# A change to a kernel

A Trainium2 kernel in Tile. Each change is traced through the code before it is run; then its result is given, and at the end why.

## The inputs

From the reference program:

~~~python
kernel_name = 'mk_adj_seq_d2_adj_256_1d97db'
~~~

The reference program's inputs, by name, type and shape:

~~~text
x: float32 [64, 256, 256]
adj: int32 [64, 256, 256]
L0_gnn_Wq: float32 [256, 256]
L0_gnn_bq: float32 [256]
L0_gnn_Wk: float32 [256, 256]
L0_gnn_bk: float32 [256]
L0_gnn_Wv: float32 [4, 256, 256]
L0_gnn_bv: float32 [4, 256]
L0_gnn_Wo: float32 [256, 256]
L0_gnn_bo: float32 [256]
L0_gnn_W1: float32 [256, 1024]
L0_gnn_b1: float32 [1024]
L0_gnn_W2: float32 [1024, 256]
L0_gnn_b2: float32 [256]
L0_gnn_g1: float32 [256]
L0_gnn_beta1: float32 [256]
L0_gnn_g2: float32 [256]
L0_gnn_beta2: float32 [256]
L1_gnn_W1: float32 [256, 256]
L1_gnn_a1: float32 [512, 1]
L1_gnn_W2: float32 [256, 256]
L1_gnn_a2: float32 [512, 1]
L1_gnn_w_ff1: float32 [256, 1024]
L1_gnn_b_ff1: float32 [1024]
L1_gnn_w_ff2: float32 [1024, 256]
L1_gnn_b_ff2: float32 [256]
L1_gnn_g_ln1: float32 [256]
L1_gnn_b_ln1: float32 [256]
L1_gnn_g_ln2: float32 [256]
L1_gnn_b_ln2: float32 [256]
~~~

## The kernel

This version passes the check below.

~~~python
import math
from contextlib import ExitStack
import concourse.bass as bass
import concourse.tile as tile
from concourse import mybir
from concourse.masks import make_identity
from concourse._compat import with_exitstack
F32 = mybir.dt.float32
I32 = mybir.dt.int32
U8 = mybir.dt.uint8
BF16 = mybir.dt.bfloat16
AF = mybir.ActivationFunctionType
ALU = mybir.AluOpType
AX = mybir.AxisListType
P = 128
EPS = 1e-5
ALPHA = 0.2
NEG = -9000000000000000.0
def _row(ap, n):
    return bass.AP(tensor=ap.tensor, offset=ap.offset, ap=[[0, P], [1, n]])
def _col(ap, n):
    return bass.AP(tensor=ap.tensor, offset=ap.offset, ap=[[1, P], [P, n // P]])
@with_exitstack
def kernel_body(
    ctx: ExitStack,
    tc: tile.TileContext,
    x, adj,
    Wq, bq, Wk, bk, Wv, bv, Wo, bo, W1, b1, W2, b2, g1, beta1, g2, beta2,
    gW1, ga1, gW2, ga2, w_ff1, b_ff1, w_ff2, b_ff2, g_ln1, b_ln1, g_ln2, b_ln2,
    out,
):
    nc = tc.nc
    B, N, D = x.shape
    R = Wv.shape[0]
    FF = W1.shape[1]
    H = 8
    DH = D // H
    KD = D // P
    KF = FF // P
    C = N // P
    HQ = P // DH
    EX = D + 4
    PERIOD = 60.0
    assert (N, D, R, FF, DH, C, HQ) == (256, 256, 4, 1024, 32, 2, 4)
    const = ctx.enter_context(tc.tile_pool(name="const", bufs=1))
    fp = ctx.enter_context(tc.tile_pool(name="front", bufs=2))
    ap = ctx.enter_context(tc.tile_pool(name="attn", bufs=2))
    bp = ctx.enter_context(tc.tile_pool(name="dense", bufs=2))
    small = ctx.enter_context(tc.tile_pool(name="small", bufs=6))
    ps_mm = ctx.enter_context(tc.tile_pool(name="ps_mm", bufs=3, space=bass.MemoryType.PSUM))
    ps_s = ctx.enter_context(tc.tile_pool(name="ps_s", bufs=1, space=bass.MemoryType.PSUM))
    ps_o = ctx.enter_context(tc.tile_pool(name="ps_o", bufs=1, space=bass.MemoryType.PSUM))
    def mm_tile(shape, name, dt=F32):
        return ps_mm.tile(shape, dt, tag="mm", name=name)
    def bc(t, shape):
        return t[:, None, :].to_broadcast(shape)
    ident = const.tile([P, P], F32, name="ident")
    make_identity(nc, ident)
    ident_h = const.tile([P, P], BF16, name="ident_h")
    nc.vector.tensor_copy(ident_h, ident)
    nhalf = const.tile([P, 2], F32, name="nhalf")
    nc.vector.memset(nhalf, -0.5)
    negc = const.tile([P, 1], F32, name="negc")
    nc.vector.memset(negc, NEG)
    def weight(w, name):
        k, n = w.shape[0] // P, w.shape[1]
        t = const.tile([P, k, n], F32, name=name)
        nc.scalar.dma_start(t, w.rearrange("(k p) n -> p k n", p=P))
        return t
    def rowvec(v, n, name):
        t = const.tile([P, n], F32, name=name)
        nc.scalar.dma_start(t, _row(v, n))
        return t
    def colvec(v, n, name):
        t = const.tile([P, n // P], F32, name=name)
        nc.scalar.dma_start(t, _col(v, n))
        return t
    def load_front(g):
        xin = fp.tile([P, C, D], F32, tag="xin", name=f"xin{g}")
        nc.sync.dma_start(xin, x[g].rearrange("(c p) d -> p c d", p=P))
        adi = fp.tile([P, C, N], I32, tag="adi", name=f"adi{g}")
        nc.sync.dma_start(adi, adj[g].rearrange("(c p) d -> p c d", p=P))
        return xin, adi
    loaded = {0: load_front(0)}
    wq, wk = weight(Wq, "wq"), weight(Wk, "wk")
    bq_c, bk_c = colvec(bq, D, "bq_c"), colvec(bk, D, "bk_c")
    scale = 1.0 / math.sqrt(DH)
    bqs_c = const.tile([P, KD], F32, name="bqs_c")
    nc.vector.tensor_scalar(bqs_c, bq_c, scale, None, op0=ALU.mult)
    wv = const.tile([P, KD, KD, R, P], F32, name="wv")
    for k in range(KD):
        for m in range(KD):
            nc.scalar.dma_start(
                wv[:, k, m], Wv[:, k * P:(k + 1) * P, m * P:(m + 1) * P].rearrange("r p n -> p r n"))
    bv_r = const.tile([P, KD, R, P], F32, name="bv_r")
    for m in range(KD):
        nc.scalar.dma_start(
            bv_r[:, m], bass.AP(tensor=bv.tensor, offset=bv.offset + m * P, ap=[[0, P], [D, R], [1, P]]))
    wo, bo_r = weight(Wo, "wo"), rowvec(bo, D, "bo_r")
    g1_r, be1_r = rowvec(g1, D, "g1_r"), rowvec(beta1, D, "be1_r")
    w1, b1_c = weight(W1, "w1"), colvec(b1, FF, "b1_c")
    w2, b2_r = weight(W2, "w2"), rowvec(b2, D, "b2_r")
    g2_r, be2_r = rowvec(g2, D, "g2_r"), rowvec(beta2, D, "be2_r")
    gw1 = bp.tile([P, KD, D], F32, tag="sT", name="gw1", bufs=3)
    nc.scalar.dma_start(gw1, gW1.rearrange("(k p) n -> p k n", p=P))
    gx = const.tile([P, KD, EX], F32, name="gx")
    nc.scalar.dma_start(gx[:, :, :D], gW2.rearrange("(k p) n -> p k n", p=P))
    a2c = const.tile([P, KD, 2], F32, name="a2c")
    for a, t, first in ((ga2, a2c, 0), (ga1, gx, D + 2)):
        for i, half in enumerate((1, 0)):
            nc.scalar.dma_start(
                t[:, :, first + i:first + i + 1],
                bass.AP(tensor=a.tensor, offset=a.offset + half * D, ap=[[1, P], [P, KD], [1, 1]]),
            )
    gext = const.tile([P, KD, EX], F32, name="gext")
    gl1_r, bl1_r = rowvec(g_ln1, D, "gl1_r"), rowvec(b_ln1, D, "bl1_r")
    f1, bf1_c = weight(w_ff1, "f1"), colvec(b_ff1, FF, "bf1_c")
    f2, bf2_r = weight(w_ff2, "f2"), rowvec(b_ff2, D, "bf2_r")
    gl2_r, bl2_r = rowvec(g_ln2, D, "gl2_r"), rowvec(b_ln2, D, "bl2_r")
    def gat_weights():
        def transposed(w, name):
            pt = mm_tile([P, KD, D], f"{name}_ps")
            for k in range(KD):
                for f in range(KD):
                    nc.tensor.transpose(pt[:, f, k * P:(k + 1) * P], w[:, k, f * P:(f + 1) * P], ident)
            t = bp.tile([P, KD, D], F32, tag="sT", name=name, bufs=3)
            nc.vector.tensor_copy(t, pt)
            return t
        w2T = transposed(gx, "gw2T")
        pu = mm_tile([P, KD, 2], "gu_ps")
        for k in range(KD):
            for f in range(KD):
                nc.tensor.matmul(pu[:, k, :], w2T[:, f, k * P:(k + 1) * P], a2c[:, f, :],
                                 start=(f == 0), stop=(f == KD - 1))
        nc.vector.tensor_copy(gx[:, :, D:D + 2], pu)
        w1T = transposed(gw1, "gw1T")
        for k in range(KD):
            p = mm_tile([P, EX], f"gext_ps{k}")
            for f in range(KD):
                nc.tensor.matmul(p, w1T[:, f, k * P:(k + 1) * P], gx[:, f, :],
                                 start=(f == 0), stop=(f == KD - 1))
            nc.vector.tensor_copy(gext[:, k, :], p)
    plan = []
    def at(t, f, *args):
        plan.append((t, len(plan), f, args))
    def by_feature(src, name, pool, tag, bufs):
        t = pool.tile([P, KD, N], F32, tag=tag, name=name, bufs=bufs)
        p = mm_tile([P, KD, N], f"{name}_ps")
        for k in range(KD):
            for c in range(C):
                nc.tensor.transpose(p[:, k, c * P:(c + 1) * P], src[:, c, k * P:(k + 1) * P], ident)
        nc.scalar.copy(t, p)
        return t
    class Norm:
        def __init__(self, gain, shift, name):
            self.gain, self.shift, self.name = gain, shift, name
        def stats(self, y):
            self.y, name = y, self.name
            st = small.tile([P, C, 6], F32, tag="st", name=f"st_{name}")
            self.mv = small.tile([P, C, 2], F32, tag="mv", name=f"mv_{name}")
            for c in range(C):
                nc.vector.bn_stats(st[:, c, :], y[:, c, :])
                nc.vector.bn_aggr(self.mv[:, c, :], st[:, c, :])
            self.ve = small.tile([P, C], F32, tag="ve", name=f"ve_{name}")
            nc.vector.tensor_scalar(self.ve, self.mv[:, :, 1], EPS, None, op0=ALU.add)
        def root(self):
            self.rs = small.tile([P, C], F32, tag="rs", name=f"rs_{self.name}")
            nc.gpsimd.tensor_tensor(self.rs, self.ve, nhalf, ALU.pow)
        def apply(self):
            for c in range(C):
                yc = self.y[:, c, :]
                nc.vector.scalar_tensor_tensor(yc, yc, self.mv[:, c, 0:1], self.gain,
                                               op0=ALU.subtract, op1=ALU.mult)
                nc.vector.scalar_tensor_tensor(yc, yc, self.rs[:, c:c + 1], self.shift,
                                               op0=ALU.mult, op1=ALU.add)
    class Ffn:
        def __init__(self, wa, ba, func, wb, row, name):
            self.wa, self.ba, self.func, self.wb, self.row, self.name = wa, ba, func, wb, row, name
        def begin(self, src):
            self.sT = by_feature(src, f"{self.name}_T", bp, "sT", 3)
            self.r = bp.tile([P, C, D], F32, tag="res", name=f"{self.name}_res", bufs=4)
            nc.gpsimd.tensor_tensor(self.r, src, bc(self.row, [P, C, D]), ALU.add)
        def up(self, f0):
            if f0 == 0:
                self.h = bp.tile([P, KF, N], F32, tag="ff", name=f"{self.name}_h")
            p = mm_tile([P, 2, N], f"{self.name}_ps{f0}")
            for f in range(f0, f0 + 2):
                for k in range(KD):
                    nc.tensor.matmul(p[:, f - f0, :], self.wa[:, k, f * P:(f + 1) * P], self.sT[:, k, :],
                                     start=(k == 0), stop=(k == KD - 1))
            for f in range(f0, f0 + 2):
                nc.scalar.activation(self.h[:, f, :], p[:, f - f0, :], self.func, bias=self.ba[:, f:f + 1])
        def down(self, c, f0):
            if (c, f0) == (0, 0):
                self.p = ps_o.tile([P, C, D], F32, tag="po", name=f"{self.name}_po")
            for f in range(f0, f0 + 2):
                nc.tensor.matmul(self.p[:, c, :], self.h[:, f, c * P:(c + 1) * P], self.wb[:, f, :],
                                 start=(f == 0), stop=(f == KF - 1))
        def end(self):
            nc.vector.tensor_tensor(self.r, self.p, self.r, ALU.add)
    class Graph:
        def __init__(self, g):
            self.g = g
        def load(self):
            if self.g not in loaded:
                loaded[self.g] = load_front(self.g)
        def x_by_feature(self):
            xin, adi = loaded.pop(self.g)
            self.adb = fp.tile([P, C, N], BF16, tag="adb", name=f"adb{self.g}")
            nc.gpsimd.tensor_copy(self.adb, adi)
            self.xT = by_feature(xin, f"xT{self.g}", fp, "xT", 2)
        def adj_transposed(self):
            p = mm_tile([P, C, N], f"aT_ps{self.g}", BF16)
            for jc in range(C):
                for ic in range(C):
                    nc.tensor.transpose(p[:, jc, ic * P:(ic + 1) * P],
                                        self.adb[:, ic, jc * P:(jc + 1) * P], ident_h)
            self.adT = fp.tile([P, C, N], BF16, tag="adT", name=f"adT{self.g}")
            nc.scalar.copy(self.adT, p)
        def mask(self, r):
            g = self.g
            if r == 0:
                self.rel = fp.tile([P, R - 1, C, N], U8, tag="rel", name=f"rel{g}", bufs=3)
                self.rel_l = fp.tile([P, C, N], BF16, tag="rell", name=f"rell{g}", bufs=3)
                self.no = fp.tile([P, C, N], U8, tag="no", name=f"no{g}", bufs=4)
            if r == R:
                nc.gpsimd.tensor_scalar(self.no, self.adT, 0.0, None, op0=ALU.is_le)
            else:
                nc.gpsimd.tensor_scalar(self.rel[:, r] if r < R - 1 else self.rel_l, self.adT, float(r), None,
                                        op0=ALU.is_equal)
        def queries_keys(self, m):
            g = self.g
            if m == 0:
                self.qT = fp.tile([P, KD, N], F32, tag="qT", name=f"qT{g}")
                self.kT = fp.tile([P, KD, N], F32, tag="kT", name=f"kT{g}")
            p = mm_tile([P, 2, N], f"qk_ps{g}_{m}")
            for i, w in enumerate((wq, wk)):
                for k in range(KD):
                    nc.tensor.matmul(p[:, i, :], w[:, k, m * P:(m + 1) * P], self.xT[:, k, :],
                                     start=(k == 0), stop=(k == KD - 1))
            for i, (t, s, bias) in enumerate(((self.qT, scale, bqs_c), (self.kT, 1.0, bk_c))):
                nc.scalar.activation(t[:, m, :], p[:, i, :], AF.Identity, bias=bias[:, m:m + 1], scale=s)
        def values(self, m, jc):
            if jc == 0:
                self.v = ap.tile([P, C, R, P], F32, tag="v", name=f"v{self.g}_{m}")
            p = mm_tile([P, R * P], f"v_ps{self.g}_{m}_{jc}")
            for k in range(KD):
                nc.tensor.matmul(p, self.xT[:, k, jc * P:(jc + 1) * P],
                                 wv[:, k, m].rearrange("p r n -> p (r n)"),
                                 start=(k == 0), stop=(k == KD - 1))
            nc.vector.tensor_tensor(self.v[:, jc].rearrange("p r n -> p (r n)"), p,
                                    bv_r[:, m].rearrange("p r n -> p (r n)"), ALU.add)
        def scores(self, m):
            self.s4 = ps_s.tile([P, HQ, C * N], F32, tag="s", name=f"s{self.g}_{m}")
            for ic in range(C):
                for h in range(HQ):
                    hp = slice(h * DH, (h + 1) * DH)
                    nc.tensor.matmul(self.s4[:, h, ic * N:(ic + 1) * N], self.qT[hp, m, ic * P:(ic + 1) * P],
                                     self.kT[hp, m, :], start=True, stop=True)
            self.nmax, self.e, self.den, self.rden, self.es, self.pm, self.pm_l = ([None] * HQ for _ in range(7))
        def maximum(self, m, h):
            self.nmax[h] = small.tile([P, C], F32, tag="nmax", name=f"nmax{self.g}_{m}_{h}")
            nc.vector.tensor_reduce(self.nmax[h], self.s4[:, h].rearrange("p (c n) -> p c n", c=C), AX.X,
                                    ALU.max, negate=True)
        def exponential(self, m, h):
            n = f"{self.g}_{m}_{h}"
            self.e[h] = e = ap.tile([P, C, N], F32, tag="e", name=f"e{n}", bufs=4)
            self.den[h] = small.tile([P, C], F32, tag="den", name=f"den{n}")
            for ic in range(C):
                nc.scalar.activation(e[:, ic, :], self.s4[:, h, ic * N:(ic + 1) * N], AF.Exp,
                                     bias=self.nmax[h][:, ic:ic + 1], accum_out=self.den[h][:, ic:ic + 1])
        def reciprocal(self, m, h):
            self.rden[h] = small.tile([P, C], F32, tag="rden", name=f"rden{self.g}_{m}_{h}")
            nc.vector.reciprocal(self.rden[h], self.den[h])
        def normalise(self, m, h):
            e = self.e[h]
            for ic in range(C):
                nc.gpsimd.tensor_scalar(e[:, ic, :], e[:, ic, :], self.rden[h][:, ic:ic + 1], 1.0,
                                        op0=ALU.mult, op1=ALU.mult)
        def transposed(self, m, h):
            for jc in range(C):
                for ic in range(C):
                    nc.tensor.transpose(self.s4[:, h, jc * N + ic * P:jc * N + (ic + 1) * P],
                                        self.e[h][:, ic, jc * P:(jc + 1) * P], ident)
        def masked(self, m, h):
            n = f"{self.g}_{m}_{h}"
            self.es[h] = ap.tile([P, C * N], F32, tag="es", name=f"es{n}")
            nc.scalar.copy(self.es[h], self.s4[:, h])
            self.pm[h] = ap.tile([P, R - 1, C * N], F32, tag="pm", name=f"pm{n}", bufs=4)
            nc.vector.tensor_tensor(self.pm[h], self.rel.rearrange("p r c n -> p r (c n)"),
                                    bc(self.s4[:, h], [P, R - 1, C * N]), ALU.mult)
        def masked_last(self, m, h):
            self.pm_l[h] = ap.tile([P, C * N], F32, tag="pm3", name=f"pm3{self.g}_{m}_{h}", bufs=4)
            nc.gpsimd.tensor_tensor(self.pm_l[h], self.rel_l.rearrange("p c n -> p (c n)"), self.es[h], ALU.mult)
        def heads_out(self, m, rs):
            if rs[0] == 0:
                self.po = mm_tile([P, N], f"po{self.g}_{m}")
            for r in rs:
                for jc in range(C):
                    js = slice(jc * N, (jc + 1) * N)
                    for h in range(HQ):
                        hp = slice(h * DH, (h + 1) * DH)
                        w = self.pm[h][:, r, js] if r < R - 1 else self.pm_l[h][:, js]
                        nc.tensor.matmul(self.po[hp, :], self.v[:, jc, r, hp], w,
                                         start=(r == 0 and jc == 0), stop=(r == R - 1 and jc == C - 1))
            if rs[-1] == R - 1:
                if m == 0:
                    self.oT = ap.tile([P, KD, N], F32, tag="oT", name=f"oT{self.g}")
                nc.scalar.copy(self.oT[:, m, :], self.po)
        def load_residual(self):
            self.y = bp.tile([P, C, D], F32, tag="y", name=f"y{self.g}")
            nc.sync.dma_start(self.y, x[self.g].rearrange("(c p) d -> p c d", p=P))
        def residual_bias(self):
            nc.gpsimd.tensor_tensor(self.y, self.y, bc(bo_r, [P, C, D]), ALU.add)
        def out_product(self):
            p = mm_tile([P, C, D], f"wo_ps{self.g}")
            for c in range(C):
                for m in range(KD):
                    nc.tensor.matmul(p[:, c, :], self.oT[:, m, c * P:(c + 1) * P], wo[:, m, :],
                                     start=(m == 0), stop=(m == KD - 1))
            nc.vector.tensor_tensor(self.y, p, self.y, ALU.add)
        def gat_first(self):
            self.hT = by_feature(self.ffa.r, f"hT{self.g}", bp, "sT", 3)
        def gat_product(self):
            self.w = bp.tile([P, C, EX], F32, tag="wh", name=f"ga{self.g}_wh", bufs=3)
            for c in range(C):
                p = mm_tile([P, EX], f"ga{self.g}_wps{c}")
                for k in range(KD):
                    nc.tensor.matmul(p, self.hT[:, k, c * P:(c + 1) * P], gext[:, k, :],
                                     start=(k == 0), stop=(k == KD - 1))
                nc.scalar.copy(self.w[:, c, :], p)
        def gat_scores(self, right, left, name):
            w = self.w
            pi = mm_tile([P, N], f"{name}_ips")
            for c in range(C):
                nc.tensor.transpose(pi[:, c * P:(c + 1) * P], w[:, c, left:left + 1].to_broadcast([P, P]), ident)
            self.z = bp.tile([P, C, N], F32, tag="z", name=f"{name}_z", bufs=3)
            for c in range(C):
                nc.scalar.activation(self.z[:, c, :], pi, AF.Identity, bias=w[:, c, right:right + 1])
        def gat_mask(self, name):
            z = self.z
            nc.vector.scalar_tensor_tensor(z, z, ALPHA, z, op0=ALU.mult, op1=ALU.max)
            nc.vector.copy_predicated(z, self.no, negc[:, :, None].to_broadcast([P, C, N]))
            self.gmax = small.tile([P, C], F32, tag="gmax", name=f"{name}_max")
            nc.vector.tensor_reduce(self.gmax, z, AX.X, ALU.max, negate=True)
        def gat_exponential(self, name):
            self.gden = small.tile([P, C], F32, tag="gden", name=f"{name}_den")
            for c in range(C):
                nc.scalar.activation(self.z[:, c, :], self.z[:, c, :], AF.Exp, bias=self.gmax[:, c:c + 1],
                                     accum_out=self.gden[:, c:c + 1])
        def gat_divide(self, left, name):
            rden = small.tile([P, C], F32, tag="grden", name=f"{name}_rden")
            nc.vector.reciprocal(rden, self.gden)
            for c in range(C):
                nc.vector.tensor_scalar(self.w[:, c, :left], self.w[:, c, :left], rden[:, c:c + 1], None,
                                        op0=ALU.mult)
        def gat_second(self):
            wb = bp.tile([P, C, EX], F32, tag="wh", name=f"gb{self.g}_wh", bufs=3)
            for ic in range(C):
                p = mm_tile([P, D + 2], f"h1_ps{self.g}_{ic}")
                for jc in range(C):
                    nc.tensor.matmul(p, self.z[:, jc, ic * P:(ic + 1) * P], self.w[:, jc, :D + 2],
                                     start=(jc == 0), stop=(jc == C - 1))
                nc.scalar.copy(wb[:, ic, :D + 2], p)
            self.w = wb
        def gat_out(self):
            p = mm_tile([P, C, D], f"h2_ps{self.g}")
            for ic in range(C):
                for jc in range(C):
                    nc.tensor.matmul(p[:, ic, :], self.z[:, jc, ic * P:(ic + 1) * P], self.w[:, jc, :D],
                                     start=(jc == 0), stop=(jc == C - 1))
            nc.vector.tensor_tensor(self.ffa.r, p, self.ffa.r, ALU.add)
        def store(self):
            nc.sync.dma_start(out[self.g].rearrange("(c p) d -> p c d", p=P), self.ffb.r)
        def timetable(self):
            g = self.g
            t0 = g * PERIOD
            def to(t, f, *args):
                at(t0 + t, f, *args)
            def norm(t, src, gain, shift, name):
                n = Norm(gain, shift, name)
                to(t, lambda: n.stats(src()))
                to(t + 1.5, n.root)
                to(t + 3.5, n.apply)
            def ffn(t_begin, t, f, src):
                to(t_begin, lambda: f.begin(src()))
                for i in range(KF // 2):
                    to(t + 3.75 * i, f.up, 2 * i)
                for i in range(KF):
                    to(t + 15.0 + 1.875 * i, f.down, i // 4, 2 * (i % 4))
                to(t + 30.0, f.end)
            to(-20.0, self.load)
            to(14.0, self.x_by_feature)
            to(17.0, self.adj_transposed)
            to(20.0, self.queries_keys, 0)
            to(24.0, self.queries_keys, 1)
            for r in range(R + 1):
                to(29.0 + 2.0 * r, self.mask, r)
            for m in range(KD):
                s = 38.0 + 30.0 * m
                to(s, self.scores, m)
                to(s + 2.0, self.values, m, 0)
                to(s + 14.0, self.values, m, 1)
                for h in range(HQ):
                    to(s + 1.5 + 0.9 * h, self.maximum, m, h)
                    to(s + 2.5 + 1.6 * h, self.exponential, m, h)
                    to(s + 4.2 + 1.6 * h, self.reciprocal, m, h)
                    to(s + 4.6 + 1.6 * h, self.normalise, m, h)
                    to(s + 8.0 + 3.0 * h, self.transposed, m, h)
                    to(s + 8.7 + 3.0 * h, self.masked, m, h)
                    to(s + 9.5 + 3.0 * h, self.masked_last, m, h)
                to(s + 22.0, self.heads_out, m, (0, 1))
                to(s + 24.0, self.heads_out, m, (2, 3))
            to(70.0, self.load_residual)
            to(85.0, self.residual_bias)
            to(95.0, self.out_product)
            norm(97.0, lambda: self.y, g1_r, be1_r, f"x1_{g}")
            self.ffa = Ffn(w1, b1_c, AF.Gelu, w2, b2_r, f"ffa{g}")
            ffn(106.0, 109.0, self.ffa, lambda: self.y)
            norm(139.2, lambda: self.ffa.r, g2_r, be2_r, f"x2_{g}")
            to(146.0, self.gat_first)
            to(147.5, self.gat_product)
            for t, left, name in ((150.0, D + 3, f"ga{g}"), (161.0, D + 1, f"gb{g}")):
                to(t, self.gat_scores, left - 1, left, name)
                to(t + 1.3, self.gat_mask, name)
                to(t + 4.0, self.gat_exponential, name)
                to(t + 6.0, self.gat_divide, left - 1 if left == D + 1 else left, name)
            to(158.5, self.gat_second)
            to(170.0, self.gat_out)
            norm(172.0, lambda: self.ffa.r, gl1_r, bl1_r, f"x3_{g}")
            self.ffb = Ffn(f1, bf1_c, AF.Relu, f2, bf2_r, f"ffb{g}")
            ffn(181.0, 199.0, self.ffb, lambda: self.ffa.r)
            norm(229.2, lambda: self.ffb.r, gl2_r, bl2_r, f"o{g}")
            to(234.0, self.store)
    at(2 * PERIOD, gat_weights)
    for g in range(B):
        Graph(g).timetable()
    with tc.manual_schedule():
        for _, _, f, args in sorted(plan, key=lambda p: p[:2]):
            f(*args)
_INS = ["x", "adj"] + ["L0_gnn_" + n for n in (
    "Wq", "bq", "Wk", "bk", "Wv", "bv", "Wo", "bo", "W1", "b1", "W2", "b2",
    "g1", "beta1", "g2", "beta2",
)] + ["L1_gnn_" + n for n in (
    "W1", "a1", "W2", "a2", "w_ff1", "b_ff1", "w_ff2", "b_ff2",
    "g_ln1", "b_ln1", "g_ln2", "b_ln2",
)]
_OUT = (64, 256, 256)
def kernel(**inputs):
    import numpy as _np
    import concourse.bacc as _bacc
    from concourse.bass_utils import run_bass_kernel_spmd as _run
    nc = _bacc.Bacc("TRN2", target_bir_lowering=False, num_devices=1)
    arrays, args = {}, []
    for name in _INS:
        a = _np.ascontiguousarray(inputs[name])
        arrays[f"in_{name}_dram"] = a
        args.append(nc.dram_tensor(f"in_{name}_dram", a.shape, mybir.dt.from_np(a.dtype), kind="ExternalInput").ap())
    args.append(nc.dram_tensor("out_0_dram", _OUT, F32, kind="ExternalOutput").ap())
    with tile.TileContext(nc) as tc:
        kernel_body(tc, *args)
    r = _run(nc, [arrays], core_ids=[0])
    return r.results[0]["out_0_dram"]
~~~

## The check

Each version is built for the chip and then run in the instruction-level simulator with its race detector on. The run must end, and the outputs must be finite and agree with the reference within bounds. A version can fail by a data race, a semaphore race, a deadlock, NaN or inf, wrong values, a read of memory that it has not written, or a refusal by the build. The simulator fills memory that was never written with NaN and refuses most reads of bytes that still belong to an earlier tile. Tile gives a tile its slot at its first write; tiles of one tag take their slots in the order in which the code first writes them, while other ready work may be reordered; a deadlock over slots is found when the kernel is built. The race detector takes semaphore waits and drains, with what follows from them, as order. Queue order serves between TensorE's matmuls and transposes, except in the row-tile case below; on another engine it does not order a compute instruction's write after an earlier compute instruction's read, whatever the distance. It also counts as data races, when nothing orders them, two engines on one PSUM bank and 32-partition quadrant, reads included; two matmuls from different row tiles of one tiling mode into one bank and quadrant; and two Pool instructions in which different Q7 cores both read or both write the same 16 partitions, the cores being counted from each operand's start partition. A wait on an engine's compute instruction covers its earlier compute instructions. Most reads of SBUF or PSUM bytes last written under another tensor's name are refused, padding included.

## Change 1, to the kernel above

~~~diff
--- before.py
+++ after.py
@@ -160,6 +160,7 @@
             self.mv = small.tile([P, C, 2], F32, tag="mv", name=f"mv_{name}")
             for c in range(C):
                 nc.vector.bn_stats(st[:, c, :], y[:, c, :])
+            for c in range(C):
                 nc.vector.bn_aggr(self.mv[:, c, :], st[:, c, :])
             self.ve = small.tile([P, C], F32, tag="ve", name=f"ve_{name}")
             nc.vector.tensor_scalar(self.ve, self.mv[:, :, 1], EPS, None, op0=ALU.add)
@@ -171,6 +172,8 @@
                 yc = self.y[:, c, :]
                 nc.vector.scalar_tensor_tensor(yc, yc, self.mv[:, c, 0:1], self.gain,
                                                op0=ALU.subtract, op1=ALU.mult)
+            for c in range(C):
+                yc = self.y[:, c, :]
                 nc.vector.scalar_tensor_tensor(yc, yc, self.rs[:, c:c + 1], self.shift,
                                                op0=ALU.mult, op1=ALU.add)
     class Ffn:
@@ -200,7 +203,7 @@
             nc.vector.tensor_tensor(self.r, self.p, self.r, ALU.add)
     class Graph:
         def __init__(self, g):
-            self.g = g
+            self.g, self.v = g, {}
         def load(self):
             if self.g not in loaded:
                 loaded[self.g] = load_front(self.g)
@@ -242,32 +245,32 @@
                 nc.scalar.activation(t[:, m, :], p[:, i, :], AF.Identity, bias=bias[:, m:m + 1], scale=s)
         def values(self, m, jc):
             if jc == 0:
-                self.v = ap.tile([P, C, R, P], F32, tag="v", name=f"v{self.g}_{m}")
+                self.v[m] = ap.tile([P, C, R, P], F32, tag="v", name=f"v{self.g}_{m}")
             p = mm_tile([P, R * P], f"v_ps{self.g}_{m}_{jc}")
             for k in range(KD):
                 nc.tensor.matmul(p, self.xT[:, k, jc * P:(jc + 1) * P],
                                  wv[:, k, m].rearrange("p r n -> p (r n)"),
                                  start=(k == 0), stop=(k == KD - 1))
-            nc.vector.tensor_tensor(self.v[:, jc].rearrange("p r n -> p (r n)"), p,
+            nc.vector.tensor_tensor(self.v[m][:, jc].rearrange("p r n -> p (r n)"), p,
                                     bv_r[:, m].rearrange("p r n -> p (r n)"), ALU.add)
         def scores(self, m):
-            self.s4 = ps_s.tile([P, HQ, C * N], F32, tag="s", name=f"s{self.g}_{m}")
+            self.s4 = [ps_s.tile([P, C * N], F32, tag=f"s{h}", name=f"s{h}_{self.g}_{m}") for h in range(HQ)]
             for ic in range(C):
                 for h in range(HQ):
                     hp = slice(h * DH, (h + 1) * DH)
-                    nc.tensor.matmul(self.s4[:, h, ic * N:(ic + 1) * N], self.qT[hp, m, ic * P:(ic + 1) * P],
+                    nc.tensor.matmul(self.s4[h][:, ic * N:(ic + 1) * N], self.qT[hp, m, ic * P:(ic + 1) * P],
                                      self.kT[hp, m, :], start=True, stop=True)
             self.nmax, self.e, self.den, self.rden, self.es, self.pm, self.pm_l = ([None] * HQ for _ in range(7))
         def maximum(self, m, h):
             self.nmax[h] = small.tile([P, C], F32, tag="nmax", name=f"nmax{self.g}_{m}_{h}")
-            nc.vector.tensor_reduce(self.nmax[h], self.s4[:, h].rearrange("p (c n) -> p c n", c=C), AX.X,
+            nc.vector.tensor_reduce(self.nmax[h], self.s4[h].rearrange("p (c n) -> p c n", c=C), AX.X,
                                     ALU.max, negate=True)
         def exponential(self, m, h):
             n = f"{self.g}_{m}_{h}"
             self.e[h] = e = ap.tile([P, C, N], F32, tag="e", name=f"e{n}", bufs=4)
             self.den[h] = small.tile([P, C], F32, tag="den", name=f"den{n}")
             for ic in range(C):
-                nc.scalar.activation(e[:, ic, :], self.s4[:, h, ic * N:(ic + 1) * N], AF.Exp,
+                nc.scalar.activation(e[:, ic, :], self.s4[h][:, ic * N:(ic + 1) * N], AF.Exp,
                                      bias=self.nmax[h][:, ic:ic + 1], accum_out=self.den[h][:, ic:ic + 1])
         def reciprocal(self, m, h):
             self.rden[h] = small.tile([P, C], F32, tag="rden", name=f"rden{self.g}_{m}_{h}")
@@ -280,15 +283,15 @@
         def transposed(self, m, h):
             for jc in range(C):
                 for ic in range(C):
-                    nc.tensor.transpose(self.s4[:, h, jc * N + ic * P:jc * N + (ic + 1) * P],
+                    nc.tensor.transpose(self.s4[h][:, jc * N + ic * P:jc * N + (ic + 1) * P],
                                         self.e[h][:, ic, jc * P:(jc + 1) * P], ident)
         def masked(self, m, h):
             n = f"{self.g}_{m}_{h}"
             self.es[h] = ap.tile([P, C * N], F32, tag="es", name=f"es{n}")
-            nc.scalar.copy(self.es[h], self.s4[:, h])
+            nc.scalar.copy(self.es[h], self.s4[h])
             self.pm[h] = ap.tile([P, R - 1, C * N], F32, tag="pm", name=f"pm{n}", bufs=4)
             nc.vector.tensor_tensor(self.pm[h], self.rel.rearrange("p r c n -> p r (c n)"),
-                                    bc(self.s4[:, h], [P, R - 1, C * N]), ALU.mult)
+                                    bc(self.s4[h], [P, R - 1, C * N]), ALU.mult)
         def masked_last(self, m, h):
             self.pm_l[h] = ap.tile([P, C * N], F32, tag="pm3", name=f"pm3{self.g}_{m}_{h}", bufs=4)
             nc.gpsimd.tensor_tensor(self.pm_l[h], self.rel_l.rearrange("p c n -> p (c n)"), self.es[h], ALU.mult)
@@ -301,7 +304,7 @@
                     for h in range(HQ):
                         hp = slice(h * DH, (h + 1) * DH)
                         w = self.pm[h][:, r, js] if r < R - 1 else self.pm_l[h][:, js]
-                        nc.tensor.matmul(self.po[hp, :], self.v[:, jc, r, hp], w,
+                        nc.tensor.matmul(self.po[hp, :], self.v[m][:, jc, r, hp], w,
                                          start=(r == 0 and jc == 0), stop=(r == R - 1 and jc == C - 1))
             if rs[-1] == R - 1:
                 if m == 0:
@@ -399,25 +402,25 @@
             for m in range(KD):
                 s = 38.0 + 30.0 * m
                 to(s, self.scores, m)
-                to(s + 2.0, self.values, m, 0)
-                to(s + 14.0, self.values, m, 1)
+                to(s - 6.0, self.values, m, 0)
+                to(s - 3.0, self.values, m, 1)
                 for h in range(HQ):
-                    to(s + 1.5 + 0.9 * h, self.maximum, m, h)
-                    to(s + 2.5 + 1.6 * h, self.exponential, m, h)
-                    to(s + 4.2 + 1.6 * h, self.reciprocal, m, h)
-                    to(s + 4.6 + 1.6 * h, self.normalise, m, h)
-                    to(s + 8.0 + 3.0 * h, self.transposed, m, h)
-                    to(s + 8.7 + 3.0 * h, self.masked, m, h)
-                    to(s + 9.5 + 3.0 * h, self.masked_last, m, h)
-                to(s + 22.0, self.heads_out, m, (0, 1))
-                to(s + 24.0, self.heads_out, m, (2, 3))
+                    to(s + 1.5 + 0.75 * h, self.maximum, m, h)
+                    to(s + 2.5 + 1.4 * h, self.exponential, m, h)
+                    to(s + 5.5 + 1.5 * h, self.reciprocal, m, h)
+                    to(s + 6.0 + 1.5 * h, self.normalise, m, h)
+                    to(s + 11.0 + 3.0 * h, self.transposed, m, h)
+                    to(s + 11.7 + 3.0 * h, self.masked, m, h)
+                    to(s + 12.5 + 3.0 * h, self.masked_last, m, h)
+                to(s + 25.0, self.heads_out, m, (0, 1))
+                to(s + 27.0, self.heads_out, m, (2, 3))
             to(70.0, self.load_residual)
             to(85.0, self.residual_bias)
-            to(95.0, self.out_product)
-            norm(97.0, lambda: self.y, g1_r, be1_r, f"x1_{g}")
+            to(97.0, self.out_product)
+            norm(99.0, lambda: self.y, g1_r, be1_r, f"x1_{g}")
             self.ffa = Ffn(w1, b1_c, AF.Gelu, w2, b2_r, f"ffa{g}")
-            ffn(106.0, 109.0, self.ffa, lambda: self.y)
-            norm(139.2, lambda: self.ffa.r, g2_r, be2_r, f"x2_{g}")
+            ffn(107.0, 110.0, self.ffa, lambda: self.y)
+            norm(140.2, lambda: self.ffa.r, g2_r, be2_r, f"x2_{g}")
             to(146.0, self.gat_first)
             to(147.5, self.gat_product)
             for t, left, name in ((150.0, D + 3, f"ga{g}"), (161.0, D + 1, f"gb{g}")):
@@ -429,9 +432,9 @@
             to(170.0, self.gat_out)
             norm(172.0, lambda: self.ffa.r, gl1_r, bl1_r, f"x3_{g}")
             self.ffb = Ffn(f1, bf1_c, AF.Relu, f2, bf2_r, f"ffb{g}")
-            ffn(181.0, 199.0, self.ffb, lambda: self.ffa.r)
-            norm(229.2, lambda: self.ffb.r, gl2_r, bl2_r, f"o{g}")
-            to(234.0, self.store)
+            ffn(181.0, 200.0, self.ffb, lambda: self.ffa.r)
+            norm(230.2, lambda: self.ffb.r, gl2_r, bl2_r, f"o{g}")
+            to(235.0, self.store)
     at(2 * PERIOD, gat_weights)
     for g in range(B):
         Graph(g).timetable()
~~~

### Trace

1. Hunks in diff order.
 - `stats`: both `bn_stats` calls come before both `bn_aggr` calls. Tiles `st`, `mv`.
 - `apply`: both subtract passes come before both `rs` passes. Tile `y`.
 - `Graph.__init__`: `self.v` becomes a dict.
 - `values`, `heads_out`: index `self.v[m]`, tag "v", 2 slots.
 - `scores` and its readers: one four-bank tile becomes four one-bank tiles, tags "s0".."s3", pool `ps_s`.
 - Attention timetable: `values` at s-6 and s-3. Softmax, transpose, mask and `heads_out` move.
 - Dense timetable: `out_product`, norms, Ffns and `store` move by 1 to 2 units. Tags "mm", "res", "sT", "ff", "po", "y".

2. Norm `stats`. `bn_stats(st[:, c, :])` runs for c=0,1, then `bn_aggr(self.mv[:, c, :], st[:, c, :])`. Each c has its own 6 columns of `st` and 2 columns of `mv`, so c=1 does not overwrite what c=0 later reads. Both operations are on VectorE, where queue order alone does not make a read after write safe. The tiles are pool tiles accessed by ordinary Tile instructions, so the dependency is tracked. `ve` reads `mv[:, :, 1]` after both. The values are unchanged.

3. Norm `apply`. The second loop rebinds `yc = self.y[:, c, :]`, so each c gets its own half. Each half still gets (y-mean)*gain, then *rs+shift. Nothing in the first pass reads `rs`.

4. PSUM space. `ps_mm` has 3 slots of 2 KiB (the largest tiles are [P,2,256] F32 and [P,512] F32): 3 banks. `ps_s` has four tags, bufs=1, [P,512] F32 = 2048 bytes each: 4 banks. `ps_o` has 1. The total is 8, exactly the 8 banks and the same as before.

5. Could row tiles meet in one bank in `scores`? The operands use `hp = slice(h * DH, (h + 1) * DH)`, so row tile h starts at partition 32h. The output is `self.s4[h][:, ic*N:(ic+1)*N]`. Row tile 0 writes only bank s0 and row tile 3 only s3. For ic=0 and ic=1 the same row tile writes the same bank in columns 0-255 and 256-511. This is one PSUM tile per row tile. The ic=1 start clears has_written bits for the bank, not data, and the ic=0 group is one finished matmul. Closed by that index.

6. Reuse of s0..s3. `transposed` for h=3 is at s+20 and `masked` at s+20.7. The next `scores` is at s+30, including across graphs: 38, 68, 98, 128. Each new first write waits for releases whose accesses all come earlier in issue order. No cycle forms. Transposes overwrite scores after `exponential(h)` has read them, and `normalise` feeds `e` to the transpose, which gives a data chain as well.

7. Two engines on one bank: `masked` reads `self.s4[h]` with ScalarE and with VectorE. Reads against reads collide on PSUM. Both go through the same tensor, and Tile's bank tracker orders same-bank pairs of engines within a tensor. `maximum(h+1)` and `exponential(h)` now touch different tensors, which are also different banks. `masked_last` on Pool reads `es`, in SBUF, so no Pool operand is in PSUM.

8. Operand forms. `bc(self.s4[h], ...)` applies `t[:, None, :]` to a two-dimensional tile, as with `bo_r`, giving [P,1,512] broadcast to [P,3,512], which matches `pm` and `rel`. The `rearrange("p (c n) -> p c n", c=C)` splits 512 into 2x256. `tensor_tensor` still has one PSUM input (`s4`) and one SBUF input (`rel`).

9. Live range of v. For graph-relative time, v[0] is first written at 32 and last read at 65 (`heads_out` s+27). v[1] is first written at 62 and last read at 95. The next graph's v[0] is written at 92, and its v[1] at 122. At 62, v[0] is live and the other slot's previous owner (last graph's v[1]) ended at 35. At 92, v[1] is live and v[0] ended at 65. Two slots suffice. A single `self.v` would have been replaced at 62 before `heads_out(0)` at 63; the dict key `self.v[m]` avoids that.

10. Does `values` have its inputs early? `xT` is written at 14 and `values(0,0)` is at 32. The last `xT` read is `values(1,1)` at 65. The next `xT` writes are at 74 and 134, with two slots. All eight column ranges of v[m] are written by jc=0 and jc=1 before 63 or 93: v[1] by 65, v[0] by 35.

11. Could the long-held `po` tile starve "mm"? It is held from 63 to 65 and from 93 to 95, modulo 60 from 3 to 5 and 33 to 35. Other "mm" first writes modulo 60 are 0 (`gat_weights`), 1, 1.25, 2, 5, 14, 17, 20, 20, 23.75, 24, 26, 27.5, 27.5, 30, 31.25, 32, 35, 37, 38.5, 41, 47, 50, 50, 53.75, 57.5. None is strictly inside either interval. At the tie 65, `heads_out(0,(2,3))` was added in an earlier m trip than `values(1,1)`, so it sorts first. At 95, graph g's entry was added before graph g+1's. Even a reversed tie would need only one more of three slots.

12. Softmax order for h=3: maximum s+3.75, exponential s+6.7, reciprocal s+10, normalise s+10.5, transposed s+20, masked s+20.7, masked_last s+21.5, heads_out s+25. For h=0: 1.5, 2.5, 5.5, 6, 11, 11.7, 12.5. Every producer comes first. For m=1, `scores` at 68 resets the `pm` lists after their last read at 65. `e`, `pm` and `pm3` have four slots: e's last read is s+20 against a next write at s+32.5; pm's is s+27 against s+41.7. `es` has two, each read 0.8 later. `nmax`, `den` and `rden` need at most four of six.

13. Masks. `mask(R)` is at 37, `rel_l` at 35, and the first `masked` is at 49.7. The last is at 88.7, against the three-slot `rel` rewritten each 60.

14. Dense order. `oT` is complete at 95, `out_product` at 97, stats 99, root 100.5, apply 102.5, ffa begin 107, up 110 to 121.25, down 125 to 138.125, end 140, norm 140.2 to 143.7, `gat_first` 146. ffb: begin 181, up 200, down 215 to 228.125, end 230, norm to 233.7, store 235. All in dependency order.

15. Dense slots. "po" (one bank): ffa 125-140 and ffb 215-230, modulo 60 5-20 and 35-50, disjoint. "ff": modulo 60 ffa 50-78.125, ffb 20-48.125; two slots suffice. "res": ffa.r 107-181, ffb.r 181-235; the peak is 3 of 4. "y": 70-107, rewritten at 130.

16. `gat_weights` at 120 holds "sT" tightly: `gw1`, graph 0's ffa_T (live until 121.25) and `gw2T` fill three slots. Does `gw1T` wait for ffa_T? No: `transposed(gw1, ...)` finishes reading `gw1` before `nc.vector.tensor_copy(t, pt)` first writes `gw1T`, and `gw2T` was last read by `gu_ps`. A slot is free without the later `up(6)`. In steady state ffa_T (47-61.25), ffb_T (1-31.25) and hT (26-27.5) need at most two.

17. Weighing. No fault was found in order, banks, slots or shapes. The riskiest new access is v[1]'s write before v[0]'s last read, closed by `self.v[m]` with tag "v" at two slots. Next come the scores banks, closed by `self.s4[h]` for row tile h. The forecast is a pass; the remaining doubt lies in slot handling of the shifted timetable.

Verdict before the run: it passes the check (chance of passing: 92 in 100).

### Result

The version passed the check. It also gave the right result on a Trainium2 chip.

## Why change 1 passed

A near version read memory that it had not written, or went out of bounds:

~~~text
RuntimeError: Attempt to read data for sbuf tensor v0_1_305 (id: 80) accessed memory that's uninitialized
~~~

From that version to this one:

~~~diff
--- before.py
+++ after.py
@@ -204,5 +204,5 @@
     class Graph:
         def __init__(self, g):
-            self.g = g
+            self.g, self.v = g, {}
         def load(self):
             if self.g not in loaded:
@@ -246,5 +246,5 @@
         def values(self, m, jc):
             if jc == 0:
-                self.v = ap.tile([P, C, R, P], F32, tag="v", name=f"v{self.g}_{m}")
+                self.v[m] = ap.tile([P, C, R, P], F32, tag="v", name=f"v{self.g}_{m}")
             p = mm_tile([P, R * P], f"v_ps{self.g}_{m}_{jc}")
             for k in range(KD):
@@ -252,5 +252,5 @@
                                  wv[:, k, m].rearrange("p r n -> p (r n)"),
                                  start=(k == 0), stop=(k == KD - 1))
-            nc.vector.tensor_tensor(self.v[:, jc].rearrange("p r n -> p (r n)"), p,
+            nc.vector.tensor_tensor(self.v[m][:, jc].rearrange("p r n -> p (r n)"), p,
                                     bv_r[:, m].rearrange("p r n -> p (r n)"), ALU.add)
         def scores(self, m):
@@ -305,5 +305,5 @@
                         hp = slice(h * DH, (h + 1) * DH)
                         w = self.pm[h][:, r, js] if r < R - 1 else self.pm_l[h][:, js]
-                        nc.tensor.matmul(self.po[hp, :], self.v[:, jc, r, hp], w,
+                        nc.tensor.matmul(self.po[hp, :], self.v[m][:, jc, r, hp], w,
                                          start=(r == 0 and jc == 0), stop=(r == R - 1 and jc == C - 1))
             if rs[-1] == R - 1:
~~~

The easiest place to break is the early `values` call. With `to(s - 6.0, self.values, m, 0)`, the m=1 tile is created at 62 (68 - 6). `heads_out` for m=0 runs at 63 and 65 (38 + 25 and 38 + 27). The line `self.v[m] = ap.tile(...)` keeps both tiles reachable, and `self.v[m][:, jc, r, hp]` picks the right one. Tag "v" has two slots, and at 92 the next graph needs only the one whose last read was at 65.

The near version kept one `self.v`. Its `heads_out` at 63 would then read `v0_1`: the jc=0 half was written at 62, but the jc=1 half comes only from `values(1, 1)` at 65. The message names `v0_1_305` as uninitialized, which fits. That the reader is this matmul is likely, since the message does not name it.

The rule comes from the check: a version can fail by a read of memory that it has not written. Tile orders accesses to the tile that the code names and cannot know that another was meant. In the kernel before the change, `values(1, 0)` ran at 70, after the last m=0 read at 62, so one attribute was enough.

The trace in hindsight. Steps 9 and 10 decided it: both v tiles are live from 62 to 65, the dict keeps them apart, and v[1]'s second half is written only at 65. Step 9 already named the single `self.v` fault that the near version's message shows. The recounted times, slots and eight PSUM banks agree. The pass settles the doubt of step 17 about slots in the shifted timetable, and the chip run also gave the right result. Step 7 rests on Tile's ordering of same-bank accesses within a tensor, which a page states, not on a guess.

To carry over. When a software-pipelined timetable moves a producer for the next trip ahead of the last consumer of this trip, check that each attribute holding a tile is keyed by trip, and that the tag has a slot for every tile then live.
